# A change to a kernel

A Trainium2 kernel in raw Bass. Each change is traced through the code before it is run; then its result is given, and at the end why.

## The inputs

From the reference program:

~~~python
kernel_name = 'mk_decoder_preln_d1_seqx_r8_1f55f2'
~~~

The reference program's inputs, by name, type and shape:

~~~text
x: float32 [4, 256, 256]
ctx_512: float32 [4, 1601, 64]
L0_attn_wq: float32 [2048, 256]
L0_attn_wk: float32 [512, 256]
L0_attn_wv: float32 [512, 256]
L0_attn_wo: float32 [256, 2048]
L0_xattn_Wq: float32 [256, 256]
L0_xattn_Wkv_expand: float32 [512, 64]
L0_xattn_Wout: float32 [256, 256]
L0_ffn_w_gate: float32 [256, 1024]
L0_ffn_w_up: float32 [256, 1024]
L0_ffn_w_down: float32 [1024, 256]
~~~

## The kernel

This version passes the check below. Parts that the changes do not touch are left out, as marked.

~~~python
from contextlib import ExitStack
import numpy as np
import concourse.bass as bass
from concourse import mybir
ALU = mybir.AluOpType
ACT = mybir.ActivationFunctionType
AX = mybir.AxisListType
F32 = mybir.dt.float32
BF16 = mybir.dt.bfloat16
P = 128
B, S, D = 4, 256, 256
KT = D // P
TT = S // P
H, KV, HD = 32, 8, 64
R = H // KV
HALF = HD // 2
WIN = 32
QB = 32
NQB = S // QB
WK = QB + WIN
PAIRS = KV // 2
GROUPS = KV // 4
QG = GROUPS * R
RG = QG + GROUPS
XH, XD, L = 16, 16, 64
HG = XH * XD // P
HPT = P // XD
XU0, XU1 = 4, 8
XU = XU0 + XU1
UNITS = NQB + XU
FF = 1024
# ... lines 32 to 56 stand in the diff
    batches, m = divmod(n, RG)
    return batches * (4 * GROUPS + 2 * QG) + (4 * m if m <= GROUPS else 4 * GROUPS + 2 * (m - GROUPS))
def build(nc, x, ctxT, wqk, wv, wo, xwq, xwk, xwv, xwo, wgu, wd, trig, masks, ident, rowmask, out):
    es = ExitStack()
    with es:
        def sb(name, shape, dt=F32):
            return es.enter_context(nc.sbuf_tensor(name, shape, dt))
        def sem(name):
            return es.enter_context(nc.semaphore(name))
        wqk_sb = sb("wqk_sb", [P, KT, RG, 2, P])
        wv_sb = sb("wv_sb", [P, KT, KV * HD])
        wo_sb = sb("wo_sb", [P, PAIRS, R, D])
        xwq_sb = sb("xwq_sb", [P, KT, D])
        xwk_sb = sb("xwk_sb", [L, D])
        xwv_sb = sb("xwv_sb", [L, D])
# ... lines 72 to 88 stand in the diff
        rstd = sb("rstd", [P, 3, TT])
        xn = sb("xn", [P, 3, TT, D])
        xnT = sb("xnT", [P, 3, KT, S])
        rope = sb("rope", [P, 2, 2, 2, S])
# ... lines 93 to 96 left out
        prob = sb("prob", [P, ND, 512])
        mx = sb("mx", [P, ND, 8])
        total = sb("total", [P, ND, 8])
        inv = sb("inv", [P, ND, 8])
        pT = sb("pT", [P, 2, 512])
        ctx_sb = sb("ctx_sb", [L, S])
        k2T = sb("k2T", [P, HG, S])
        k2d = sb("k2d", [P, HG, HPT, S])
        v2z = sb("v2z", [P, TT, XH, 2 * XD])
# ... lines 106 to 119 stand in the diff
        s_xln = sem("s_xln")
        s_xres = sem("s_xres")
        s_ctx = sem("s_ctx")
        s_zero = sem("s_zero")
        s_cbf = sem("s_cbf")
        s_filled = [sem(f"s_filled{k}") for k in range(NM)]
        s_drained = [sem(f"s_drained{k}") for k in range(NM)]
        s_stats = sem("s_stats")
        s_mom = sem("s_mom")
        s_var = sem("s_var")
        s_rstd = sem("s_rstd")
        s_xn = sem("s_xn")
        s_addP = sem("s_addP")
        s_addV = sem("s_addV")
        s_score = sem("s_score")
        s_max = sem("s_max")
        s_sub = sem("s_sub")
        s_exp = sem("s_exp")
        s_sum = sem("s_sum")
        s_inv = sem("s_inv")
        s_norm = sem("s_norm")
        s_tr = sem("s_tr")
        s_pT = sem("s_pT")
# ... lines 143 to 149 stand in the diff
        s_part = sem("s_part")
        s_wins = sem("s_wins")
        s_kept = sem("s_kept")
        s_out = sem("s_out")
# ... lines 154 to 156 left out
        def half_banks(name, b):
            return bank(name, b).rearrange("p (t n) -> p t n", t=2)
        def wait_filled(eng, name, b):
            k, n = ring_use(name, b)
            eng.wait_ge(s_filled[k], n + 1)
        def wait_drained(eng, name, b):
            k, n = ring_use(name, b)
            eng.wait_ge(s_drained[k], n + 1)
        def wait_before(eng, name, b):
            wait_drained(eng, name, b - 1 if not isinstance(b, int) or b else None)
        def filled(name, b):
            return s_filled[ring_use(name, b)[0]]
        def drained(name, b):
            return s_drained[ring_use(name, b)[0]]
        block = es.enter_context(nc.Block())
        @block.sync
        def _(sp):
# ... lines 174 to 192 stand in the diff
            sp.dma_start(wgu_sb[:], wgu).then_inc(s_wgu, 16)
            sp.dma_start(wd_sb[:], wd).then_inc(s_wd, 16)
            for b in range(B):
# ... lines 196 to 207 stand in the diff
            def claim(name, b):
                k, n = ring_use(name, b)
                if not (isinstance(n, int) and n == 0):
                    pe.wait_ge(s_drained[k], n)
            def transpose_norm(name, b, which, n):
                claim(name, b)
                pe.wait_ge(s_xn, n)
                o = half_banks(name, b)
                for k in range(KT):
                    for t in range(TT):
                        mm = pe.transpose(o[:, k, t * P:(t + 1) * P], xn[:, which, t, k * P:(k + 1) * P],
                                          ident_sb[:])
                mm.then_inc(filled(name, b), 1)
            def rope_group(name, b, g):
                claim(name, b)
                o = half_banks(name, b)
                for half in range(2):
                    for k in range(KT):
                        mm = pe.matmul(o[:, half, :], wqk_sb[:, k, g, half, :], xnT[:, 0, k, :],
                                       start=(k == 0), stop=(k == KT - 1))
                mm.then_inc(filled(name, b), 1)
            def v_tile(name, b, t):
                claim(name, b)
                for k in range(KT):
                    mm = pe.matmul(bank(name, b), xnT[:, 0, k, t * P:(t + 1) * P], wv_sb[:, k, :],
                                   start=(k == 0), stop=(k == KT - 1))
                mm.then_inc(filled(name, b), 1)
# ... lines 235 to 248 stand in the diff
                                       skip_group_check=True)
# ... lines 250 to 263 stand in the diff
                                   start=False, stop=True, skip_group_check=True)
                mm.then_inc(s_score, 1)
            def unit_transpose(b, i):
                u = UNITS * b + i
                pe.wait_ge(s_norm, u + 1)
# ... lines 269 to 273 left out
                mm.then_inc(s_tr, 1)
            def unit_values(b, i):
# ... lines 276 to 278 left out
                if i < NQB:
                    if i == 0:
                        wait_before(pe, "v0", b)
                        wait_before(pe, "v1", b)
                        if not (isinstance(b, int) and b == 0):
                            pe.wait_ge(s_o2T, b)
                    else:
                        pe.wait_ge(s_oT, NQB * b + i)
                    for p in range(PAIRS):
                        mm = pe.matmul(ps[:, BANK_O, p * P:(p + 1) * P], vb[:, i, p, :], pT_i[:, p, :],
                                       start=True, stop=True)
# ... lines 290 to 296 stand in the diff
                    for pair in range(2 - tile):
                        quad = (h0 + 2 * pair) % HPT // 2
                        o = ps[32 * quad:32 * quad + 32, BANK_O, :].rearrange("p (g s) -> p g s", g=HG)
# ... lines 300 to 308 left out
            def window_out(b, t):
                if t == 0:
                    claim("wo", b)
                pe.wait_ge(s_oT, NQB * b + NQB // TT * (t + 1))
                n = 0
                for p in range(PAIRS):
                    for r in range(R):
                        mm = pe.matmul(half_banks("wo", b)[:, t, :], qs[:, p, t * P:(t + 1) * P, r],
                                       wo_sb[:, p, r, :], start=(n == 0), stop=(n == H // 2 - 1))
                        n += 1
                if t == TT - 1:
# ... lines 320 to 343 stand in the diff
                for t in range(TT):
                    for g in range(HG):
                        mm = pe.matmul(half_banks("out", b)[:, t, :], o2T[:, g, t * P:(t + 1) * P],
                                       xwo_sb[:, g, :], start=(g == 0), stop=(g == HG - 1))
                mm.then_inc(filled("out", b), 1)
            def gate_up(b, c, j):
                for w, name in enumerate(("gate", "up")):
                    use = f"{name}{c}{j}"
                    claim(use, b)
                    for m in range(2):
                        for k in range(KT):
                            mm = pe.matmul(half_banks(use, b)[:, m, :], wgu_sb[:, k, w, c * 4 + 2 * j + m, :],
                                           xnT[:, 2, k, :], start=(k == 0), stop=(k == KT - 1))
                    mm.then_inc(filled(use, b), 1)
# ... lines 358 to 366 stand in the diff
                if c == FC - 1:
                    mm.then_inc(filled("down", b), 1)
            def batch(b, more):
# ... lines 370 to 429 stand in the diff
            pe.wait_ge(s_xw, 16 * 4)
            pe.wait_ge(s_wgu, 16)
            pe.wait_ge(s_wd, 16)
            for b in range(B):
                batch(b, b + 1 < B)
        @block.vector
        def _(dve):
            def layer_norm(src, which, n):
                for t in range(TT):
                    ins = dve.bn_stats(stats[:, which, t, :], src[:, t, :])
                ins.then_inc(s_stats, 1)
                dve.wait_ge(s_stats, n)
                for t in range(TT):
                    ins = dve.bn_aggr(moments[:, which, t, :], stats[:, which, t, :])
                ins.then_inc(s_mom, 1)
                dve.wait_ge(s_mom, n)
                dve.tensor_scalar(vareps[:, which, :], moments[:, which, :, 1], EPS, None,
                                  ALU.add).then_inc(s_var, 1)
                dve.wait_ge(s_rstd, n)
                for t in range(TT):
                    ins = dve.tensor_scalar(xn[:, which, t, :], src[:, t, :], moments[:, which, t, 0:1],
                                            rstd[:, which, t:t + 1], ALU.subtract, ALU.mult)
                ins.then_inc(s_xn, 1)
            def rope_group(name, b, g, n):
                wait_filled(dve, name, b)
                if n > 2:
                    dve.wait_ge(s_addP, pool_sums(n - 2))
                src = half_banks(name, b)
# ... lines 458 to 464 stand in the diff
                ring = (n - 1) % 2
                cos, sin = rope[:, ring, 0], rope[:, ring, 1]
                if g < QG:
                    G, r = g // R, g % R
                    for up in range(2):
                        rows = slice(64 * up, 64 * up + 64)
                        ins = dve.tensor_tensor(qs[64:128, 2 * G + up, :, r], cos[rows, 1, :], sin[rows, 0, :],
                                                ALU.add)
                else:
                    G = g - QG
                    for i in range(4):
                        rows = slice(32 * i, 32 * i + 32)
                        to = 64 + 32 * (i % 2)
                        ins = dve.tensor_tensor(kd[to:to + 32, 2 * G + i // 2, i % 2, WIN:], cos[rows, 1, :],
                                                sin[rows, 0, :], ALU.add)
                ins.then_inc(s_addV, 1)
            def unit_shape(i):
                return dict(g=8 if i < NQB else (4 if i - NQB < XU0 else 2))
            def unit_max(b, i):
                u = UNITS * b + i
# ... lines 485 to 490 stand in the diff
                    dve.wait_ge(s_tr, u - ND + 1)
                dve.tensor_tensor(prob[:, i % ND, :].rearrange("p (g k) -> p g k", g=g), src,
                                  mx[:, i % ND, 0:g].unsqueeze(2).broadcast_to([P, g, 512 // g]),
                                  ALU.subtract).then_inc(s_sub, 1)
            def unit_sum(b, i):
# ... lines 496 to 507 stand in the diff
                h = hidden[:, c, 2 * j:2 * j + 2, :]
                dve.tensor_tensor(h, h, half_banks(f"up{c}{j}", b), ALU.mult)\
                   .then_inc(drained(f"up{c}{j}", b), 1)
            def sparsify(b, c):
# ... lines 512 to 521 left out
                dve.tensor_tensor(part[:, 3, :], b13, b03, ALU.add).then_inc(s_part, 1)
                dve.wait_ge(s_part, n)
                dve.tensor_tensor(wins[:, 0, :], part[:, 0, :], b01, ALU.add)
                dve.tensor_tensor(wins[:, 1, :], part[:, 1, :], b01, ALU.subtract)
                dve.tensor_tensor(wins[:, 2, :], b23, part[:, 2, :], ALU.subtract)
                dve.tensor_tensor(wins[:, 3, :], part[:, 3, :], b23, ALU.add).then_inc(s_wins, 1)
# ... lines 528 to 599 stand in the diff
        def _(pool):
            def inverse_root(which, n):
                pool.wait_ge(s_var, n)
                pool.tensor_tensor(rstd[:, which, :], vareps[:, which, :], power[:], ALU.pow).then_inc(s_rstd, 1)
            def rope_sums(name, b, g, n):
                wait_drained(pool, name, b)
                ring = (n - 1) % 2
                cos, sin = rope[:, ring, 0], rope[:, ring, 1]
                done = pool_sums(n - 1)
                if g < QG:
                    G, r = g // R, g % R
                    for up in range(2):
                        if done + up:
# ... lines 613 to 619 stand in the diff
                        if done + i:
                            pool.wait_ge(s_addP, done + i)
# ... lines 622 to 628 stand in the diff
                pool.wait_ge(s_inv, u + 1)
# ... lines 630 to 674 stand in the diff
        def _(act):
            def copy_norm(name, b, which):
                wait_filled(act, name, b)
                act.activation(xnT[:, which], half_banks(name, b), ACT.Copy)\
                   .then_inc(drained(name, b), 1)
            def v_blocks(name, b, t):
                wait_filled(act, name, b)
                src = bank(name, b).rearrange("p (c e d) -> p c e d", c=PAIRS, e=2)
                for q in range(P // QB):
                    u = P // QB * t + q
                    for e in range(2):
                        for own in range(2):
                            if u + 1 - own >= NQB:
                                continue
                            to = 64 * e + WIN * own
                            ins = act.activation(vb[to:to + QB, u + 1 - own, :, e * HD:(e + 1) * HD],
                                                 src[q * QB:(q + 1) * QB, :, e, :], ACT.Copy)
# ... lines 692 to 700 stand in the diff
                if not (isinstance(b, int) and u < 2):
                    act.wait_ge(s_av, u - 1)
                act.activation(pT[:, i % 2, :], ps[:, BANK_PT + i % 2, :], ACT.Copy).then_inc(s_pT, 1)
            def unit_out(b, i):
                act.wait_ge(s_av, UNITS * b + i + 1)
# ... lines 706 to 744 stand in the diff
                    if i >= LAG_T:
                        unit_pT(b, NQB + i - LAG_T)
                act.wait_ge(s_av, UNITS * (b + 1))
# ... lines 748 to 750 left out
                for c in range(FC):
                    for j in range(2):
                        use = f"gate{c}{j}"
                        wait_filled(act, use, b)
                        if not (isinstance(b, int) and b == 0):
                            wait_filled(act, "down", b - 1)
                        act.activation(hidden[:, c, 2 * j:2 * j + 2, :], half_banks(use, b), ACT.Silu)\
                   .then_inc(drained(use, b), 1)
                    wait_drained(act, f"up{c}1", b)
# ... lines 760 to 786 stand in the diff
           L0_xattn_Wout, L0_ffn_w_gate, L0_ffn_w_up, L0_ffn_w_down):
    import concourse.bacc as bacc
    from concourse.bass_utils import run_bass_kernel_spmd
# ... lines 790 to 794 left out
    trig, masks, ident, rowmask = constants()
# ... lines 796 to 818 left out
~~~

## The check

Each version is built for the chip and then run in the instruction-level simulator with its race detector on. The run must end, and the outputs must be finite and agree with the reference within bounds. A version can fail by a data race, a semaphore race, a deadlock, NaN or inf, wrong values, a read of memory that it has not written, or a refusal by the build. The simulator fills memory that was never written with NaN and refuses most reads of bytes that still belong to an earlier tile.

## Change 1, to the kernel above

~~~diff
--- before.py
+++ after.py
@@ -32,25 +32,24 @@
 FC = FF // (4 * P)
 EPS = 1e-5
 MASKED = -1.0e37
-LAG_T, LAG_V = 2, 3
+LAG_T, LAG_V = 3, 4
 ND = 4
+X_FILL = {1: 2, 12: 3, 13: 4}
 BANK_S, BANK_PT, BANK_O, BANK_M = 0, 2, 4, 5
 NM = 3
-FIRST_USES = ["ln1", "k0", "k1", "v0", "v1"] + [f"q{g}" for g in range(QG)]
-USES = (["ln1", "k2", "v2", "wo", "k0", "k1", "v0", "ln2", "v1", "q2", "q0", "q1", "q2n",
-         "out", "q3", "q4", "q5", "ln3", "q6", "q7"]
+NEXT_USES = ["ln1", "k0", "k1", "v0", "v1"] + [f"q{g}" for g in range(QG)]
+USES = (["xk", "xv", "ln1", "k0", "wo", "k1", "v0", "v1", "q0", "ln2", "xq", "q1", "q2", "q3", "q4",
+         "out", "q5", "q6", "ln3"]
         + [f"{w}{c}{j}" for c in range(FC) for j in range(2) for w in ("gate", "up")]
-        + ["down"])
-QNAME = ["q0", "q1", "q2n", "q3", "q4", "q5", "q6", "q7"]
-FIRST_USES = ["ln1", "k0", "k1", "v0", "v1"] + QNAME
-LAST_USES = [u for u in USES if u not in FIRST_USES]
+        + ["q7", "down"])
+LAST_USES = [u for u in USES if u not in NEXT_USES]
 def ring_use(name, b):
     if b is None:
-        n = FIRST_USES.index(name)
+        n = NEXT_USES.index(name)
         return n % NM, n // NM
     last = isinstance(b, int) and b == B - 1
     n = (LAST_USES if last else USES).index(name)
-    before = len([m for m in range(len(FIRST_USES)) if m % NM == n % NM])
+    before = len([m for m in range(len(NEXT_USES)) if m % NM == n % NM])
     per = len([m for m in range(len(USES)) if m % NM == n % NM])
     return n % NM, b * per + (before + n // NM)
 def pool_sums(n):
@@ -72,17 +71,15 @@
         xwo_sb = sb("xwo_sb", [P, HG, D])
         wgu_sb = sb("wgu_sb", [P, KT, 2, FC * 4, P])
         wd_sb = sb("wd_sb", [P, FC * 4, D])
-        trig_sb = sb("trig_sb", [P, 3, S])
-        mask_sb = sb("mask_sb", [P, 4, 512], BF16)
+        trig_sb = sb("trig_sb", [P, 2, S])
+        mask_sb = sb("mask_sb", [P, 2 * WK + P], BF16)
+        mask_f = sb("mask_f", [P, 2 * WK + P])
         ident_sb = sb("ident_sb", [P, P])
         ident_bf = sb("ident_bf", [P, P], BF16)
         rowmask_sb = sb("rowmask_sb", [P, HPT])
         power = sb("power", [P, TT])
         x_ln = sb("x_ln", [P, TT, D])
         x_res = sb("x_res", [P, TT, D])
-        x1 = sb("x1", [P, TT, D])
-        x2 = sb("x2", [P, TT, D])
-        y = sb("y", [P, TT, D])
         stats = sb("stats", [P, 3, TT, 6])
         moments = sb("moments", [P, 3, TT, 2])
         vareps = sb("vareps", [P, 3, TT])
@@ -106,14 +103,16 @@
         q2T = sb("q2T", [P, HG, S])
         o2T = sb("o2T", [P, HG, S])
         hidden = sb("hidden", [P, FC, 4, S])
-        mask_f = hidden[:].rearrange("p c j s -> p (c j s)").rearrange("p (m n) -> p m n", m=4)
         mag = sb("mag", [P, 4, S])
         beats = sb("beats", [P, 6, S], BF16)
         part = sb("part", [P, 4, S], BF16)
         wins = sb("wins", [P, 4, S], BF16)
         ps = es.enter_context(nc.psum_tensor("ps", [P, 8, 512], F32))
-        s_const = sem("s_const")
-        s_wqk = sem("s_wqk")
+        s_ident = sem("s_ident")
+        s_trig = sem("s_trig")
+        s_masks = sem("s_masks")
+        s_wk = sem("s_wk")
+        s_wq = sem("s_wq")
         s_wv = sem("s_wv")
         s_wrest = [sem(f"s_w{n}") for n in ("wo", "xattn", "gu", "d")]
         s_wo, s_xw, s_wgu, s_wd = s_wrest
@@ -143,7 +142,7 @@
         s_av = sem("s_av")
         s_oT = sem("s_oT")
         s_k2a = sem("s_k2a")
-        s_k2p = sem("s_k2p")
+        s_k2v = sem("s_k2v")
         s_o2T = sem("s_o2T")
         s_mag = sem("s_mag")
         s_beats = sem("s_beats")
@@ -174,19 +173,19 @@
             def load_x(b):
                 return x[b].rearrange("(t p) d -> p t d", p=P)
             sp.dma_start(x_ln[:], load_x(0)).then_inc(s_xln, 16)
-            sp.dma_start(ident_sb[:], ident).then_inc(s_const, 16)
+            sp.dma_start(ident_sb[:], ident).then_inc(s_ident, 16)
             for g in (QG, QG + 1):
-                sp.dma_start(wqk_sb[:, :, g], wqk[:, :, g]).then_inc(s_wqk, 16)
-            sp.dma_start(trig_sb[:], trig).then_inc(s_const, 16)
+                sp.dma_start(wqk_sb[:, :, g], wqk[:, :, g]).then_inc(s_wk, 16)
+            sp.dma_start(trig_sb[:], trig).then_inc(s_trig, 16)
             sp.dma_start(wv_sb[:], wv).then_inc(s_wv, 16)
-            for g in range(0, QG, 4):
-                sp.dma_start(wqk_sb[:, :, g:g + 4], wqk[:, :, g:g + 4]).then_inc(s_wqk, 16)
-            sp.dma_start(mask_f, masks).then_inc(s_const, 16)
-            sp.dma_start(rowmask_sb[:], rowmask).then_inc(s_const, 16)
-            sp.dma_start(x_res[:], load_x(0)).then_inc(s_xres, 16)
-            sp.dma_start(ctx_sb[:], ctxT[0]).then_inc(s_ctx, 16)
+            for g in range(0, QG, 2):
+                sp.dma_start(wqk_sb[:, :, g:g + 2], wqk[:, :, g:g + 2]).then_inc(s_wq, 16)
+            sp.dma_start(mask_f[:], masks).then_inc(s_masks, 16)
+            sp.dma_start(rowmask_sb[:], rowmask).then_inc(s_masks, 16)
             sp.dma_start(xwk_sb[:], xwk).then_inc(s_xw, 16)
             sp.dma_start(xwv_sb[:], xwv).then_inc(s_xw, 16)
+            sp.dma_start(ctx_sb[:], ctxT[0]).then_inc(s_ctx, 16)
+            sp.dma_start(x_res[:], load_x(0)).then_inc(s_xres, 16)
             sp.dma_start(wo_sb[:], wo).then_inc(s_wo, 16)
             sp.dma_start(xwq_sb[:], xwq).then_inc(s_xw, 16)
             sp.dma_start(xwo_sb[:], xwo).then_inc(s_xw, 16)
@@ -196,12 +195,13 @@
                 if b + 1 < B:
                     sp.wait_ge(s_xn, 3 * b - 1 if b else 1)
                     sp.dma_start(x_ln[:], load_x(b + 1)).then_inc(s_xln, 16)
-                    wait_drained(sp, "wo", b)
-                    sp.dma_start(x_res[:], load_x(b + 1)).then_inc(s_xres, 16)
-                    wait_filled(sp, "v2", b)
+                    wait_filled(sp, "xv", b)
                     sp.dma_start(ctx_sb[:], ctxT[b + 1]).then_inc(s_ctx, 16)
                 wait_drained(sp, "down", b)
-                sp.dma_start(out[b].rearrange("(t p) d -> p t d", p=P), y[:]).then_inc(s_out, 16)
+                sp.dma_start(out[b].rearrange("(t p) d -> p t d", p=P), x_res[:]).then_inc(s_out, 16)
+                if b + 1 < B:
+                    sp.wait_ge(s_out, 16 * (b + 1))
+                    sp.dma_start(x_res[:], load_x(b + 1)).then_inc(s_xres, 16)
             sp.wait_ge(s_out, 16 * B)
         @block.tensor
         def _(pe):
@@ -235,14 +235,20 @@
             def unit_scores(b, i):
                 u = UNITS * b + i
                 if not (isinstance(b, int) and u < 2):
-                    pe.wait_ge(s_sub, u - 1)
+                    if i < 2:
+                        pe.wait_ge(s_exp, u - 1)
+                    elif i < NQB + 2:
+                        pe.wait_ge(s_sub, NQB * b + i - 1)
+                    else:
+                        pe.wait_ge(s_exp, u - 1)
                 o = ps[:, BANK_S + i % 2, :]
                 if i < NQB:
                     if i == 0:
                         pe.wait_ge(s_addP, pool_sums(RG) * (b + 1))
                         pe.wait_ge(s_addV, RG * (b + 1))
-                    pe.matmul(o, ident_bf[:], mask_sb[:, 0 if i == 0 else 1, :], start=True, stop=False,
-                              skip_group_check=True)
+                    at = 0 if i == 0 else WK
+                    pe.matmul(o, ident_bf[:], mask_sb[:, at:at + WK].unsqueeze(1).broadcast_to([P, KV, WK]),
+                              start=True, stop=False, skip_group_check=True)
                     for p in range(PAIRS):
                         mm = pe.matmul(o[:, p * P:(p + 1) * P], qs_rows[:, p, i * P:(i + 1) * P],
                                        kd[:, p, :, i * QB:i * QB + WK], start=False, stop=(p == PAIRS - 1),
@@ -250,14 +256,15 @@
                 else:
                     j = i - NQB
                     if j == 0:
-                        wait_drained(pe, "q2", b)
+                        wait_drained(pe, "xq", b)
                         pe.wait_ge(s_k2a, b + 1)
                     if j == XU0 // HG:
-                        pe.wait_ge(s_k2p, b + 1)
+                        pe.wait_ge(s_k2v, b + 1)
                     tile = 0 if j < XU0 else 1
                     n = 4 if tile == 0 else 2
                     h0 = j * 4 if tile == 0 else (j - XU0) * 2
-                    pe.matmul(o, ident_bf[:], mask_sb[:, 2 + tile, :], start=True, stop=False,
+                    pe.matmul(o.rearrange("p (g k) -> p g k", g=n)[:, :, tile * P:(tile + 1) * P], ident_bf[:],
+                              mask_sb[:, 2 * WK:].unsqueeze(1).broadcast_to([P, n, P]), start=True, stop=False,
                               skip_group_check=True)
                     mm = pe.matmul(o, q2T[:, h0 // HPT, tile * P:(tile + 1) * P],
                                    k2d[:, h0 // HPT, h0 % HPT:h0 % HPT + n, 0:(tile + 1) * P],
@@ -290,7 +297,7 @@
                 else:
                     j = i - NQB
                     if j == 0:
-                        wait_drained(pe, "v2", b)
+                        wait_drained(pe, "xv", b)
                         pe.wait_ge(s_oT, NQB * (b + 1))
                     tile = 0 if j < XU0 else 1
                     h0 = j * 4 if tile == 0 else (j - XU0) * 2
@@ -320,24 +327,24 @@
                     mm.then_inc(filled("wo", b), 1)
             def latent_kv(b):
                 pe.wait_ge(s_ctx, 16 * (b + 1))
-                claim("k2", b)
+                claim("xk", b)
                 for g in range(HG):
-                    mm = pe.matmul(half_banks("k2", b)[:, g, :], xwk_sb[:, g * P:(g + 1) * P], ctx_sb[:],
+                    mm = pe.matmul(half_banks("xk", b)[:, g, :], xwk_sb[:, g * P:(g + 1) * P], ctx_sb[:],
                                    start=True, stop=True)
-                mm.then_inc(filled("k2", b), 1)
-                claim("v2", b)
+                mm.then_inc(filled("xk", b), 1)
+                claim("xv", b)
                 for t in range(TT):
-                    mm = pe.matmul(half_banks("v2", b)[:, t, :], ctx_sb[:, t * P:(t + 1) * P], xwv_sb[:],
+                    mm = pe.matmul(half_banks("xv", b)[:, t, :], ctx_sb[:, t * P:(t + 1) * P], xwv_sb[:],
                                    start=True, stop=True)
-                mm.then_inc(filled("v2", b), 1)
+                mm.then_inc(filled("xv", b), 1)
             def cross_q(b):
-                claim("q2", b)
+                claim("xq", b)
                 wait_drained(pe, "ln2", b)
                 for g in range(HG):
                     for k in range(KT):
-                        mm = pe.matmul(half_banks("q2", b)[:, g, :], xwq_sb[:, k, g * P:(g + 1) * P],
+                        mm = pe.matmul(half_banks("xq", b)[:, g, :], xwq_sb[:, k, g * P:(g + 1) * P],
                                        xnT[:, 1, k, :], start=(k == 0), stop=(k == KT - 1))
-                mm.then_inc(filled("q2", b), 1)
+                mm.then_inc(filled("xq", b), 1)
             def cross_out(b):
                 claim("out", b)
                 pe.wait_ge(s_o2T, b + 1)
@@ -358,9 +365,9 @@
             def down(b, c):
                 if c == 0:
                     claim("down", b)
-                pe.wait_ge(s_kept, FC * b + c + 1)
-                for t in range(TT):
-                    for j in range(4):
+                for j in range(4):
+                    pe.wait_ge(s_kept, 4 * (FC * b + c) + j + 1)
+                    for t in range(TT):
                         mm = pe.matmul(half_banks("down", b)[:, t, :], hidden[:, c, j, t * P:(t + 1) * P],
                                        wd_sb[:, c * 4 + j, :], start=(c == 0 and t == 0 and j == 0),
                                        stop=(c == FC - 1 and j == 3), skip_group_check=True)
@@ -370,60 +377,65 @@
                 for i in range(NQB + LAG_V):
                     if i < NQB:
                         unit_scores(b, i)
-                    if i == 3 and more:
-                        transpose_norm("ln1", b, 0, 3 * (b + 1) + 1 - 2)
-                    if i == NQB:
+                    if i == 1:
                         latent_kv(b)
+                    if i == 4 and more:
+                        transpose_norm("ln1", b, 0, 3 * b + 2)
                     if LAG_T <= i < NQB + LAG_T:
                         unit_transpose(b, i - LAG_T)
-                    if i == NQB + 2:
+                    if i == 8 and more:
+                        wait_drained(pe, "ln1", b)
+                        rope_group("k0", b, QG)
+                    if i == 9:
                         window_out(b, 0)
+                    if i == 10 and more:
+                        rope_group("k1", b, QG + 1)
+                    if i == 11 and more:
+                        v_tile("v0", b, 0)
                     if i >= LAG_V:
                         unit_values(b, i - LAG_V)
                 window_out(b, 1)
                 if more:
-                    wait_drained(pe, "ln1", b)
-                    rope_group("k0", b, QG)
-                    rope_group("k1", b, QG + 1)
-                    v_tile("v0", b, 0)
+                    v_tile("v1", b, 1)
+                    rope_group("q0", b, 0)
                 transpose_norm("ln2", b, 1, 3 * b + (3 if more else 2))
-                if more:
-                    v_tile("v1", b, 1)
                 cross_q(b)
+                if more:
+                    rope_group("q1", b, 1)
                 for i in range(XU + LAG_V):
                     if i < XU:
                         unit_scores(b, NQB + i)
-                    if i >= XU and more:
-                        rope_group(QNAME[i - XU], b, i - XU)
                     if LAG_T <= i < XU + LAG_T:
                         unit_transpose(b, NQB + i - LAG_T)
+                    if i in X_FILL and more:
+                        rope_group(f"q{X_FILL[i]}", b, X_FILL[i])
                     if i >= LAG_V:
                         unit_values(b, NQB + i - LAG_V)
                 cross_out(b)
                 if more:
-                    for g in range(3, 6):
-                        rope_group(QNAME[g], b, g)
+                    rope_group("q5", b, 5)
+                    rope_group("q6", b, 6)
                 transpose_norm("ln3", b, 2, 3 * b + (4 if more else 3))
-                if more:
-                    for g in range(6, QG):
-                        rope_group(QNAME[g], b, g)
                 wait_drained(pe, "ln3", b)
                 for c in range(FC):
                     for j in range(2):
                         gate_up(b, c, j)
+                if more:
+                    rope_group("q7", b, 7)
                 for c in range(FC):
                     down(b, c)
-            pe.wait_ge(s_const, 16 * 4)
+            pe.wait_ge(s_ident, 16)
             transpose_norm("ln1", None, 0, 1)
             wait_drained(pe, "ln1", None)
-            pe.wait_ge(s_wqk, 16 * (GROUPS + 2))
+            pe.wait_ge(s_wk, 16 * GROUPS)
             rope_group("k0", None, QG)
             rope_group("k1", None, QG + 1)
             pe.wait_ge(s_wv, 16)
             v_tile("v0", None, 0)
             v_tile("v1", None, 1)
+            pe.wait_ge(s_wq, 16 * (QG // 2))
             for g in range(QG):
-                rope_group(QNAME[g], None, g)
+                rope_group(f"q{g}", None, g)
             pe.wait_ge(s_cbf, 2)
             pe.wait_ge(s_zero, 3)
             pe.wait_ge(s_wo, 16)
@@ -458,7 +470,7 @@
                 ring = (n - 1) % 2
                 cos, sin = rope[:, ring, 0], rope[:, ring, 1]
                 dve.tensor_tensor(cos, src, trig_sb[:, 0:1, :].broadcast_to([P, 2, S]), ALU.mult)
-                dve.tensor_tensor(sin, src, trig_sb[:, 1:3, :], ALU.mult)\
+                dve.tensor_tensor(sin, src, trig_sb[:, 1:2, :].broadcast_to([P, 2, S]), ALU.mult)\
                    .then_inc(drained(name, b), 1)
             def rope_sums(name, b, g, n):
                 wait_drained(dve, name, b)
@@ -485,6 +497,9 @@
                 g = unit_shape(i)["g"]
                 src = ps[:, BANK_S + i % 2, :].rearrange("p (g k) -> p g k", g=g)
                 dve.wait_ge(s_score, u + 1)
+                if i >= NQB:
+                    dve.tensor_reduce(mx[:, i % ND, 0:g], src, AX.X, ALU.max, negate=True).then_inc(s_max, 1)
+                    return
                 dve.tensor_reduce(mx[:, i % ND, 0:g], src, AX.X, ALU.max).then_inc(s_max, 1)
                 dve.wait_ge(s_max, u + 1)
                 if not (isinstance(b, int) and u < ND):
@@ -496,12 +511,19 @@
                 u = UNITS * b + i
                 g = unit_shape(i)["g"]
                 dve.wait_ge(s_exp, u + 1)
-                dve.tensor_reduce(total[:, i % ND, 0:g], prob[:, i % ND, :].rearrange("p (g k) -> p g k", g=g),
-                                  AX.X, ALU.add).then_inc(s_sum, 1)
-                dve.wait_ge(s_sum, u + 1)
+                if i < NQB:
+                    dve.tensor_reduce(total[:, i % ND, 0:g],
+                                      prob[:, i % ND, :].rearrange("p (g k) -> p g k", g=g),
+                                      AX.X, ALU.add).then_inc(s_sum, 1)
+                    dve.wait_ge(s_sum, NQB * b + i + 1)
                 if not (isinstance(b, int) and u < ND):
                     dve.wait_ge(s_norm, u - ND + 1)
                 dve.reciprocal(inv[:, i % ND, 0:g], total[:, i % ND, 0:g]).then_inc(s_inv, 1)
+            def cross_keys(b):
+                wait_drained(dve, "xk", b)
+                for h in range(HPT):
+                    ins = dve.tensor_scalar(k2d[:, 1, h, :], k2T[:, 1, :], rowmask_sb[:, h:h + 1], None, ALU.mult)
+                ins.then_inc(s_k2v, 1)
             def chunk_values(b, c, j):
                 wait_filled(dve, f"up{c}{j}", b)
                 wait_drained(dve, f"gate{c}{j}", b)
@@ -528,72 +550,78 @@
                 dve.wait_ge(s_wins, n)
                 for j, (op, least) in enumerate(((ALU.is_ge, 2.0), (ALU.is_ge, 1.0), (ALU.is_ge, 0.0),
                                                  (ALU.is_le, 1.0))):
-                    ins = dve.scalar_tensor_tensor(hidden[:, c, j, :], wins[:, j, :], least, hidden[:, c, j, :],
-                                                   op, ALU.mult)
-                ins.then_inc(s_kept, 1)
+                    dve.scalar_tensor_tensor(hidden[:, c, j, :], wins[:, j, :], least, hidden[:, c, j, :],
+                                             op, ALU.mult).then_inc(s_kept, 1)
             def add_out(b):
                 wait_filled(dve, "down", b)
-                if not (isinstance(b, int) and b == 0):
-                    dve.wait_ge(s_out, 16 * b)
-                dve.tensor_tensor(y[:], half_banks("down", b), x2[:], ALU.add)\
+                dve.tensor_tensor(x_res[:], half_banks("down", b), x_res[:], ALU.add)\
                    .then_inc(drained("down", b), 1)
+            def next_group(name, b, g, k):
+                n = RG * (b + 1) + k
+                rope_group(name, b, g, n)
+                rope_sums(name, b, g, n)
             def batch(b, more):
-                for i in range(NQB + 1):
+                for i in range(NQB + LAG_V):
                     if i < NQB:
                         unit_max(b, i)
-                    if i >= 1:
+                    if 1 <= i <= NQB:
                         unit_sum(b, i - 1)
                     if i == 1 and more:
                         dve.wait_ge(s_xln, 16 * (b + 2))
                         layer_norm(x_ln, 0, 3 * b + 2)
+                    if i == 5:
+                        cross_keys(b)
+                    if i == 9 and more:
+                        next_group("k0", b, QG, 1)
+                    if i == 10 and more:
+                        next_group("k1", b, QG + 1, 2)
                 wait_filled(dve, "wo", b)
                 dve.wait_ge(s_xres, 16 * (b + 1))
-                dve.tensor_tensor(x1[:], half_banks("wo", b), x_res[:], ALU.add)\
+                dve.tensor_tensor(x_res[:], half_banks("wo", b), x_res[:], ALU.add)\
                    .then_inc(drained("wo", b), 1)
                 wait_drained(dve, "wo", b)
-                layer_norm(x1, 1, 3 * b + (3 if more else 2))
-                n = RG * (b + 1)
-                if more:
-                    for g in range(GROUPS):
-                        rope_group(f"k{g}", b, QG + g, n + g + 1)
-                        rope_sums(f"k{g}", b, QG + g, n + g + 1)
-                for i in range(XU + 1):
+                layer_norm(x_res, 1, 3 * b + (3 if more else 2))
+                if more:
+                    next_group("q0", b, 0, 3)
+                    next_group("q1", b, 1, 4)
+                for i in range(XU + LAG_V):
                     if i < XU:
                         unit_max(b, NQB + i)
-                    if i >= 1:
+                    if 1 <= i <= XU:
                         unit_sum(b, NQB + i - 1)
-                if more:
-                    for g in range(3):
-                        rope_group(QNAME[g], b, g, n + GROUPS + g + 1)
-                        rope_sums(QNAME[g], b, g, n + GROUPS + g + 1)
+                    if i in X_FILL and more:
+                        next_group(f"q{X_FILL[i]}", b, X_FILL[i], 3 + X_FILL[i])
                 wait_filled(dve, "out", b)
-                dve.tensor_tensor(x2[:], half_banks("out", b), x1[:], ALU.add)\
+                dve.tensor_tensor(x_res[:], half_banks("out", b), x_res[:], ALU.add)\
                    .then_inc(drained("out", b), 1)
                 wait_drained(dve, "out", b)
-                layer_norm(x2, 2, 3 * b + (4 if more else 3))
-                if more:
-                    for g in range(3, QG):
-                        rope_group(QNAME[g], b, g, n + GROUPS + g + 1)
-                        rope_sums(QNAME[g], b, g, n + GROUPS + g + 1)
+                layer_norm(x_res, 2, 3 * b + (4 if more else 3))
+                if more:
+                    next_group("q5", b, 5, 8)
+                    next_group("q6", b, 6, 9)
                 for c in range(FC):
                     for j in range(2):
                         chunk_values(b, c, j)
                     sparsify(b, c)
+                if more:
+                    next_group("q7", b, 7, 10)
                 add_out(b)
             dve.memset(power[:], -0.5).then_inc(s_zero, 1)
             dve.wait_ge(s_xln, 16)
             layer_norm(x_ln, 0, 1)
             dve.memset(v2z[:], 0.0).then_inc(s_zero, 1)
-            dve.wait_ge(s_const, 16 * 4)
+            dve.wait_ge(s_ident, 16)
             dve.tensor_copy(ident_bf[:], ident_sb[:]).then_inc(s_cbf, 1)
             dve.wait_ge(s_zero, 3)
+            dve.wait_ge(s_trig, 16)
             for g in range(GROUPS):
                 rope_group(f"k{g}", None, QG + g, g + 1)
                 rope_sums(f"k{g}", None, QG + g, g + 1)
-            dve.tensor_copy(mask_sb[:], mask_f).then_inc(s_cbf, 1)
             for g in range(QG):
-                rope_group(QNAME[g], None, g, GROUPS + g + 1)
-                rope_sums(QNAME[g], None, g, GROUPS + g + 1)
+                rope_group(f"q{g}", None, g, GROUPS + g + 1)
+                rope_sums(f"q{g}", None, g, GROUPS + g + 1)
+            dve.wait_ge(s_masks, 32)
+            dve.tensor_copy(mask_sb[:], mask_f[:]).then_inc(s_cbf, 1)
             for b in range(B):
                 batch(b, b + 1 < B)
         @block.gpsimd
@@ -613,7 +641,7 @@
                             pool.wait_ge(s_addP, done + up)
                         rows = slice(64 * up, 64 * up + 64)
                         pool.tensor_tensor(qs[0:64, 2 * G + up, :, r], cos[rows, 0, :], sin[rows, 1, :],
-                                           ALU.add).then_inc(s_addP, 1)
+                                           ALU.subtract).then_inc(s_addP, 1)
                 else:
                     G = g - QG
                     for i in range(4):
@@ -622,7 +650,7 @@
                         rows = slice(32 * i, 32 * i + 32)
                         to = 32 * (i % 2)
                         pool.tensor_tensor(kd[to:to + 32, 2 * G + i // 2, i % 2, WIN:], cos[rows, 0, :],
-                                           sin[rows, 1, :], ALU.add).then_inc(s_addP, 1)
+                                           sin[rows, 1, :], ALU.subtract).then_inc(s_addP, 1)
             def unit_norm(b, i):
                 u = UNITS * b + i
                 g = 8 if i < NQB else (4 if i - NQB < XU0 else 2)
@@ -630,45 +658,49 @@
                 p = prob[:, i % ND, :].rearrange("p (g k) -> p g k", g=g)
                 pool.tensor_tensor(p, p, inv[:, i % ND, 0:g].unsqueeze(2).broadcast_to([P, g, 512 // g]),
                                    ALU.mult).then_inc(s_norm, 1)
+            def next_group(name, b, g, k):
+                rope_sums(name, b, g, RG * (b + 1) + k)
+            def after_sums(b, k):
+                pool.wait_ge(s_addP, pool_sums(RG) * (b + 1) + pool_sums(k))
             def batch(b, more):
-                pool.wait_ge(s_addP, pool_sums(RG) * (b + 1))
+                after_sums(b, 0)
                 for i in range(NQB):
                     if i == 1 and more:
                         inverse_root(0, 3 * b + 2)
                     unit_norm(b, i)
+                if more:
+                    pool.wait_ge(s_norm, UNITS * b + NQB)
+                    next_group("k0", b, QG, 1)
+                    next_group("k1", b, QG + 1, 2)
+                    after_sums(b, 2)
                 inverse_root(1, 3 * b + (3 if more else 2))
-                wait_drained(pool, "k2", b)
-                for h in range(HPT):
-                    ins = pool.tensor_scalar(k2d[:, 1, h, :], k2T[:, 1, :], rowmask_sb[:, h:h + 1], None, ALU.mult)
-                ins.then_inc(s_k2p, 1)
-                n = RG * (b + 1)
-                if more:
-                    pool.wait_ge(s_k2p, b + 1)
-                    for g in range(GROUPS):
-                        rope_sums(f"k{g}", b, QG + g, n + g + 1)
-                    pool.wait_ge(s_addP, pool_sums(RG) * (b + 1) + pool_sums(GROUPS))
-                for i in range(XU):
-                    unit_norm(b, NQB + i)
-                if more:
-                    pool.wait_ge(s_norm, UNITS * (b + 1))
-                    for g in range(3):
-                        rope_sums(QNAME[g], b, g, n + GROUPS + g + 1)
-                    pool.wait_ge(s_addP, pool_sums(RG) * (b + 1) + pool_sums(GROUPS + 3))
+                if more:
+                    pool.wait_ge(s_rstd, 3 * b + 3)
+                    next_group("q0", b, 0, 3)
+                    next_group("q1", b, 1, 4)
+                    after_sums(b, 4)
+                for i in range(XU + LAG_V):
+                    if 1 <= i <= XU:
+                        unit_norm(b, NQB + i - 1)
+                    if i in X_FILL and more:
+                        pool.wait_ge(s_norm, UNITS * b + NQB + min(i, XU))
+                        g = X_FILL[i]
+                        next_group(f"q{g}", b, g, 3 + g)
+                        after_sums(b, 3 + g)
                 inverse_root(2, 3 * b + (4 if more else 3))
                 if more:
                     pool.wait_ge(s_rstd, 3 * b + 4)
-                    for g in range(3, QG):
-                        rope_sums(QNAME[g], b, g, n + GROUPS + g + 1)
+                    for g in range(5, QG):
+                        next_group(f"q{g}", b, g, 3 + g)
             pool.wait_ge(s_zero, 1)
             inverse_root(0, 1)
             pool.memset(kd[:], 0.0)
             pool.memset(vb[:], 0.0).then_inc(s_zero, 1)
             pool.wait_ge(s_zero, 3)
-            pool.wait_ge(s_const, 16 * 4)
             for g in range(GROUPS):
                 rope_sums(f"k{g}", None, QG + g, g + 1)
             for g in range(QG):
-                rope_sums(QNAME[g], None, g, GROUPS + g + 1)
+                rope_sums(f"q{g}", None, g, GROUPS + g + 1)
             for b in range(B):
                 batch(b, b + 1 < B)
         @block.scalar
@@ -692,9 +724,20 @@
                 ins.then_inc(drained(name, b), 1)
             def unit_exp(b, i):
                 u = UNITS * b + i
-                act.wait_ge(s_sub, u + 1)
-                p = prob[:, i % ND, :]
-                act.activation(p, p, ACT.Exp, scale=float((HD if i < NQB else XD) ** -0.5)).then_inc(s_exp, 1)
+                if i < NQB:
+                    act.wait_ge(s_sub, NQB * b + i + 1)
+                    act.activation(prob[:, i % ND, :], prob[:, i % ND, :], ACT.Exp, scale=HD ** -0.5)\
+                       .then_inc(s_exp, 1)
+                    return
+                act.wait_ge(s_max, u + 1)
+                act.wait_ge(s_tr, u - ND + 1)
+                g = 4 if i - NQB < XU0 else 2
+                k = 512 // g
+                for h in range(g):
+                    ins = act.activation(prob[:, i % ND, h * k:(h + 1) * k],
+                                         ps[:, BANK_S + i % 2, h * k:(h + 1) * k], ACT.Exp,
+                                         bias=mx[:, i % ND, h:h + 1], accum_out=total[:, i % ND, h:h + 1])
+                ins.then_inc(s_exp, 1)
             def unit_pT(b, i):
                 u = UNITS * b + i
                 act.wait_ge(s_tr, u + 1)
@@ -706,39 +749,42 @@
                 act.activation(qs_rows[:, :, i * P:(i + 1) * P],
                                ps[:, BANK_O, :].rearrange("p (c n) -> p c n", c=PAIRS), ACT.Copy).then_inc(s_oT, 1)
             def latent_kv(b):
-                wait_filled(act, "k2", b)
-                act.activation(k2T[:], half_banks("k2", b), ACT.Copy)\
-                   .then_inc(drained("k2", b), 1)
-                wait_filled(act, "v2", b)
-                src = half_banks("v2", b).rearrange("p t (h e d) -> p t h e d", h=XH // 2, e=2)
+                wait_filled(act, "xk", b)
+                act.activation(k2T[:], half_banks("xk", b), ACT.Copy)\
+                   .then_inc(drained("xk", b), 1)
+                wait_filled(act, "xv", b)
+                src = half_banks("xv", b).rearrange("p t (h e d) -> p t h e d", h=XH // 2, e=2)
                 for e in range(2):
                     for t in range(TT):
                         ins = act.activation(v2z[:, t, e::2, e * XD:(e + 1) * XD], src[:, t, :, e, :], ACT.Copy)
-                ins.then_inc(drained("v2", b), 1)
+                ins.then_inc(drained("xv", b), 1)
+            def cross_keys(b, h):
+                if h == 0:
+                    wait_drained(act, "xk", b)
+                ins = act.activation(k2d[:, 0, h, :], k2T[:, 0, :], ACT.Copy, scale=rowmask_sb[:, h:h + 1])
+                if h == HPT - 1:
+                    ins.then_inc(s_k2a, 1)
             def batch(b, more):
                 for i in range(NQB + LAG_V):
                     if i < NQB:
                         unit_exp(b, i)
-                    if i == 3 and more:
+                    if i == 2:
+                        latent_kv(b)
+                    if i == 4 and more:
                         copy_norm("ln1", b, 0)
                     if LAG_T <= i < NQB + LAG_T:
                         unit_pT(b, i - LAG_T)
                     if i >= LAG_V:
                         unit_out(b, i - LAG_V)
-                    if i == NQB:
-                        latent_kv(b)
-                wait_drained(act, "k2", b)
-                for h in range(HPT):
-                    ins = act.activation(k2d[:, 0, h, :], k2T[:, 0, :], ACT.Copy, scale=rowmask_sb[:, h:h + 1])
-                ins.then_inc(s_k2a, 1)
+                    if 3 <= i < 3 + HPT:
+                        cross_keys(b, i - 3)
                 if more:
                     v_blocks("v0", b, 0)
+                    v_blocks("v1", b, 1)
                 copy_norm("ln2", b, 1)
-                if more:
-                    v_blocks("v1", b, 1)
-                wait_filled(act, "q2", b)
-                act.activation(q2T[:], half_banks("q2", b), ACT.Copy)\
-                   .then_inc(drained("q2", b), 1)
+                wait_filled(act, "xq", b)
+                act.activation(q2T[:], half_banks("xq", b), ACT.Copy, scale=XD ** -0.5)\
+                   .then_inc(drained("xq", b), 1)
                 for i in range(XU + LAG_T):
                     if i < XU:
                         unit_exp(b, NQB + i)
@@ -760,27 +806,24 @@
                     if c or not (isinstance(b, int) and b == 0):
                         act.wait_ge(s_beats, FC * b + c)
                     act.activation(mag[:], hidden[:, c], ACT.Abs).then_inc(s_mag, 1)
-            act.wait_ge(s_const, 16 * 4)
             copy_norm("ln1", None, 0)
             act.wait_ge(s_zero, 3)
             v_blocks("v0", None, 0)
             v_blocks("v1", None, 1)
+            act.wait_ge(s_masks, 32)
             for b in range(B):
                 batch(b, b + 1 < B)
 def constants():
     inv_freq = (1.0 / np.float32(10000.0) ** (np.arange(0, HD, 2, dtype=np.float32) / np.float32(HD)))
     angle = np.arange(S, dtype=np.float32)[:, None] * inv_freq.astype(np.float32)[None, :]
     cos, sin = np.cos(angle).T, np.sin(angle).T
-    trig = np.tile(np.stack([cos, sin, -sin], axis=1), (4, 1, 1)).astype(np.float32)
+    trig = np.tile(np.stack([cos, sin], axis=1), (4, 1, 1)).astype(np.float32)
     q, k = np.arange(QB)[:, None], np.arange(WK)[None, :]
     hidden = (k > WIN + q) | (k < q)
     first = hidden | (k < WIN)
-    masks = np.zeros((P, 4, 512), np.float32)
-    masks[:, 0] = np.tile(np.repeat(np.where(first, MASKED, 0.0), R, 0), (1, KV))
-    masks[:, 1] = np.tile(np.repeat(np.where(hidden, MASKED, 0.0), R, 0), (1, KV))
-    later = np.where(np.arange(P)[None, :] > np.arange(P)[:, None], MASKED, 0.0)
-    masks[:, 2] = np.tile(later, (1, 4))
-    masks[:, 3] = np.tile(np.concatenate([np.zeros((P, P)), later], 1), (1, 2))
+    later = np.arange(P)[None, :] > np.arange(P)[:, None]
+    masks = np.concatenate([np.repeat(first, R, 0), np.repeat(hidden, R, 0), later], axis=1)
+    masks = np.where(masks, MASKED, 0.0).astype(np.float32)
     rowmask = (np.arange(P)[:, None] // XD == np.arange(HPT)[None, :]).astype(np.float32)
     return trig, masks, np.eye(P, dtype=np.float32), rowmask
 def kernel(x, ctx_512, L0_attn_wq, L0_attn_wk, L0_attn_wv, L0_attn_wo, L0_xattn_Wq, L0_xattn_Wkv_expand,
~~~

### Trace

1. Hunks, in order.
- Constants: `LAG_T, LAG_V = 3, 4`; `X_FILL`; `USES` and `NEXT_USES`, the ring of three PSUM banks.
- Buffers: `trig_sb`, `mask_sb` shrink; `mask_f` gets its own bytes; `x1`, `x2`, `y` go.
- Semaphores: `s_const` splits into `s_ident`, `s_trig`, `s_masks`; `s_wqk` into `s_wk`, `s_wq`; `s_k2p` becomes `s_k2v`.
- SP: `x_res` is stored and then reloaded.
- PE: score waits, broadcast masks, renamed uses, `down` order, fill schedule.
- DVE: cross maxima negated, no cross subtract or sum; `cross_keys`; residual in place; `s_kept` counts four per chunk.
- Pool: rope uses subtract; new fill order.
- ACT: cross exp reads PSUM with `bias` and `accum_out`; `k2d` filled per iteration.
- Constants: `trig` and `masks` arrays.

2. Space and ring order. Three 2048 B buffers, 1024 B of trig and 3584 B of mask go; 1024 B of `mask_f` comes. The total falls. `USES` has 19 + 8 + 2 = 29 entries. PE order in a middle batch: xk, xv (i=1), ln1 (4), k0 (8), wo (9), k1 (10), v0 (11), v1, q0, ln2, xq, q1, q2 (cross i=1), q3 (12), q4 (13), out, q5, q6, ln3, eight gates/ups, q7, down. That is `USES` exactly. The last batch gives xk, xv, wo, ln2, xq, out, ln3, gates, down, which is `LAST_USES`. The prologue matches `NEXT_USES` (13 entries: 5, 4, 4 per ring). Since each `claim` waits for the previous drain in its bank, increments of `s_drained[k]` by ACT and DVE stay serial.

3. Do the fills deadlock? v1 (index 7, ring 1) needs wo drained; DVE drains it after `window_out(b, 1)` fills it, and PE issues v1 after that. ln2 (ring 0) needs v0, drained by ACT after its window loop. xq needs v1, drained before ACT's ln2 copy. q1 needs q0, which DVE takes after its layer norm; Pool answers `inverse_root(1)` before q0's sums. q7 (27, ring 0) needs up10; DVE takes q7 after both `sparsify`, and PE issues it before `down`. Next xk needs q7, xv needs down; DVE drains both before its next batch. At cross i=1, PE fills q2 after scores(1), and DVE takes it after sum(0). No cycle.

4. Lags. PE iteration i does scores(i), transpose(i-3), values(i-4). DVE sub(i) and ACT exp(i) want `s_tr` for unit i-4, issued in PE iteration i-1. `unit_pT(i-3)` wants `s_av` through unit i-5, iteration i-1. `window_out(b, 0)` at i=9 needs `s_oT` for unit 3, which ACT gives at i=7. Lines 269-273 and 276-278 are left out; the printed waits close.

5. Score banks. Is bank `BANK_S + i % 2` overwritten while ACT reads it? For i=0, u=20: `pe.wait_ge(s_exp, u - 1)` asks 19, so unit 18 has been read. For i=2..9, `s_sub >= NQB * b + i - 1`; at b=1, i=9 this is 16, the last window unit 7. For i=10, u=30: `s_exp >= 29`, unit 28. `s_sub` and `s_sum` now grow by eight per batch, and every waiter uses `NQB * b`. DVE's read precedes ACT's through `s_max`. Closed.

6. `mx`, `total`, `prob`, `inv` for cross units. DVE rewrites an `mx` slot for unit u; ACT reads that slot in exp(u-4). `unit_sum` of u-2 has already waited `s_exp >= u - 1`. ACT rewrites `total` after `s_tr >= u - 3`, which follows norm(u-4), hence reciprocal(u-4). `prob` rests on the same wait. The reciprocal waits `s_exp >= u + 1`, and only the last head's ACTIVATE increments it; the Trainium skill states ScalarE's queue is strict FIFO.

7. Values. `negate=True` gives -max; exp(q·k·0.25 - max) matches the old scaled form because `q2T` now carries `XD ** -0.5`. Rope: old x0·cos + x1·(-sin), new x0·cos - x1·sin; the DVE half still adds sin[rows, 0]. Masks: [128, 64], [128, 64], [128, 128] concatenate to 256 columns, which is 2·WK + P.

8. The tile 1 mask matmul writes only columns 128..255 of each 256. Are the others accumulated on stale sums? It has `start=True`; the Trainium skill's PSUM page states that this clears the written bits of the whole bank, so the score matmul with `start=False` overwrites the bare columns and adds on the masked ones. Closed. `down` with j outside: (j=0, t=0) starts, (j=0, t=1) finds clear bits and overwrites; same bank, same result. `s_kept >= 4 * (FC * b + c) + j + 1` matches four increments per chunk.

9. `x_res` in place. The wo add is followed by `wait_drained(dve, "wo", b)`, the out add likewise. Does the out add overwrite while the normalisation reads? "out" is filled only after ln2's transpose waited `s_xn`, so DVE's wait on "out" covers it; "down" covers ln3. SP stores after down's drain, waits `s_out`, then reloads; DVE waits `s_xres >= 16 * (b + 1)` before the wo add. No second load is in flight on that buffer.

10. Early next-batch writes. `kd` by k0: DVE waited the last window score in `unit_max(7)`, Pool waited `s_norm` for all eight units. `qs`, shared with the rows `unit_out` writes: DVE waits wo filled, Pool goes through `s_var` of the norm after it. `vb`: ACT waited `s_av` in `unit_out(7)`. `xnT[:, 0]` at ACT i=4: ln1's fill follows q7 on PE.

11. `k2T`, `k2d`, `v2z`. ACT writes `k2T` at i=2 after `s_sub` of that batch, issued after DVE's previous `cross_keys`. ACT's heads run i=3..10 of 12, so `s_k2a` is raised once. `k2d` half 1 is first read at j=2, behind `s_k2v`. `v2z` is rewritten after `s_av >= UNITS * (b + 1)` of the previous batch. `ctx_sb` reloads after xv is filled.

12. Prologue. `s_wk` 32 from two loads, `s_wq` 64 from four, `s_xw` 64 from four. DVE waits `s_ident`, `s_trig`, and `s_masks` 32 before the mask copy; ACT waits `s_masks` for `rowmask_sb`. PE waits `s_cbf` 2 before any mask matmul. Every moved read has a writer behind a wait. The DRAM declarations for `trig` and `masks` (790-818) are left out.

13. Forecast: nothing found that fails. The riskiest new access is ACT's direct read of the score bank, closed by `pe.wait_ge(s_exp, u - 1)` in both cross cases. Residual doubt lies in operand acceptance by the builder (`negate`, strided 3-D matmul output) and in unprinted lines.

Verdict before the run: it passes the check (chance of passing: 82 in 100).

### Result

The version passed the check.

## Why change 1 passed

A near version failed with a semaphore race:

~~~text
SemaphoreRace: PE (I-110) waits for semaphore $103 s_wqk >= 32, which can be met by SP (I-54) (incremented it to 16), SP (I-55) (incremented it to 32) and also by SP (I-60) (incremented it to 80), SP (I-61) (incremented it to 96): on hardware the wait may pass after either.
~~~

From that version to this one:

~~~diff
--- before.py
+++ after.py
@@ -112,5 +112,6 @@
         s_trig = sem("s_trig")
         s_masks = sem("s_masks")
-        s_wqk = sem("s_wqk")
+        s_wk = sem("s_wk")
+        s_wq = sem("s_wq")
         s_wv = sem("s_wv")
         s_wrest = [sem(f"s_w{n}") for n in ("wo", "xattn", "gu", "d")]
@@ -175,9 +176,9 @@
             sp.dma_start(ident_sb[:], ident).then_inc(s_ident, 16)
             for g in (QG, QG + 1):
-                sp.dma_start(wqk_sb[:, :, g], wqk[:, :, g]).then_inc(s_wqk, 16)
+                sp.dma_start(wqk_sb[:, :, g], wqk[:, :, g]).then_inc(s_wk, 16)
             sp.dma_start(trig_sb[:], trig).then_inc(s_trig, 16)
             sp.dma_start(wv_sb[:], wv).then_inc(s_wv, 16)
             for g in range(0, QG, 2):
-                sp.dma_start(wqk_sb[:, :, g:g + 2], wqk[:, :, g:g + 2]).then_inc(s_wqk, 16)
+                sp.dma_start(wqk_sb[:, :, g:g + 2], wqk[:, :, g:g + 2]).then_inc(s_wq, 16)
             sp.dma_start(mask_f[:], masks).then_inc(s_masks, 16)
             sp.dma_start(rowmask_sb[:], rowmask).then_inc(s_masks, 16)
@@ -427,5 +428,5 @@
             transpose_norm("ln1", None, 0, 1)
             wait_drained(pe, "ln1", None)
-            pe.wait_ge(s_wqk, 16 * GROUPS)
+            pe.wait_ge(s_wk, 16 * GROUPS)
             rope_group("k0", None, QG)
             rope_group("k1", None, QG + 1)
@@ -433,5 +434,5 @@
             v_tile("v0", None, 0)
             v_tile("v1", None, 1)
-            pe.wait_ge(s_wqk, 16 * (GROUPS + QG // 2))
+            pe.wait_ge(s_wq, 16 * (QG // 2))
             for g in range(QG):
                 rope_group(f"q{g}", None, g)
~~~

The near version broke at the prologue's weight loads. The change wants PE to start `rope_group("k0", None, QG)` once two key groups are in, while four query loads, queued later by SP, may already be running.

In the near version all six loads raised `s_wqk`: 6 × 16 = 96 in total, and PE waited for 32. The message says that wait can be met by SP I-54 and I-55 (to 16 and 32) and also by I-60 and I-61 (to 80 and 96). I-54 and I-55 are likely the two key loads, I-60 and I-61 the last query loads; the message gives no buffers.

This version raises `s_wk` from the key loads only. `pe.wait_ge(s_wk, 16 * GROUPS)` asks 32, all that `s_wk` ever receives, so no other load can stand in. `s_wq` receives 4 × 16 = 64, and its wait asks 64.

The message supplies the checker's rule. The Trainium skill's DMA page supplies the chip's: DMAs finish engine by engine, so a later DMA's increments can fill the count on a shared semaphore before the earlier data has landed. The near version on a chip is not run.

The kernel before the change shared `s_wqk` too, but `pe.wait_ge(s_wqk, 16 * (GROUPS + 2))` asked 64, the full total of its four loads.

The trace in hindsight. The forecast was right. Step 12 decided the place the near version broke: "`s_wk` 32 from two loads, `s_wq` 64 from four" matches both waits, so each asks for its semaphore's whole total. The step gave the counts but not the danger of one semaphore shared by loads still in flight, and step 13 ranked ACT's read of the score bank as riskier.



The result settles step 13's doubt about the builder accepting `negate` and the strided matmul output. Step 4 noted left-out lines for the transposes and values, and step 12 for the DRAM declarations; the pass covers them in the simulator only.

To carry over. When a change makes a wait come earlier than a DMA semaphore's full total, list every load that raises that semaphore and may be in flight then; the wait is sound if it asks for all that those loads give.
